# A change to a kernel

A Trainium2 kernel in raw Bass. Each change is traced through the code before it is run; then its result is given, and at the end why.

## The inputs

From the reference program:

~~~python
kernel_name = 'mk_gnn_ffn_d2_gnn_r32_7d6529'
~~~

The reference program's inputs, by name, type and shape:

~~~text
x: float32 [512, 512]
src: int32 [16384]
dst: int32 [16384]
edge_attr_16: float32 [16384, 16]
edge_weight: float32 [16384]
L0_gnn_Wq: float32 [512, 512]
L0_gnn_bq: float32 [512]
L0_gnn_Wk: float32 [512, 512]
L0_gnn_bk: float32 [512]
L0_gnn_Wv: float32 [512, 512]
L0_gnn_bv: float32 [512]
L0_gnn_Wo: float32 [512, 512]
L0_gnn_bo: float32 [512]
L0_gnn_We: float32 [16, 8]
L0_gnn_be: float32 [8]
L0_ffn_router_w: float32 [512, 8]
L0_ffn_router_b: float32 [8]
L0_ffn_gate_up_proj: float32 [8, 512, 2048]
L0_ffn_gate_up_proj_bias: float32 [8, 2048]
L0_ffn_down_proj: float32 [8, 1024, 512]
L0_ffn_down_proj_bias: float32 [8, 512]
L1_gnn_ln_gamma: float32 [512]
L1_gnn_ln_beta: float32 [512]
L1_gnn_cheb_W: float32 [5, 512, 512]
L1_gnn_cheb_b: float32 [512]
L1_gnn_lin_W: float32 [512, 512]
L1_gnn_lin_b: float32 [512]
L1_ffn_Wr: float32 [8, 512]
L1_ffn_br: float32 [8]
L1_ffn_W1: float32 [8, 512, 1024]
L1_ffn_b1: float32 [8, 1024]
L1_ffn_W2: float32 [8, 1024, 512]
L1_ffn_b2: float32 [8, 512]
~~~

## The kernel

This version passes the check below. Parts that the changes do not touch are left out, as marked.

~~~python
from contextlib import ExitStack
import concourse.bass as bass
from concourse import mybir
from concourse.alu_op_type import AluOpType as ALU
ACT = mybir.ActivationFunctionType
F32 = mybir.dt.float32
F16 = mybir.dt.float16
I32 = mybir.dt.int32
U32 = mybir.dt.uint32
AX_X = mybir.AxisListType.X
P = 128
X_SCALE = 16.0
W_SCALE = 256.0
XW_BACK = 1.0 / (X_SCALE * W_SCALE)
# ... lines 15 to 21 left out
class Chain:
    def __init__(self, eng, sem):
        self.eng, self.sem, self.base, self.k = eng, sem, 0, 0
    def add(self, ins):
        self.k += 1
        ins.then_inc(self.sem, 1)
    def link(self, ins):
        self.k += 1
        ins.then_inc(self.sem, 1)
        self.eng.wait_ge(self.sem, self.base + self.k)
def build_network(nc, a, out):
    N, D = a["x"].shape
    T = N // P
    K = D // P
    C = a["src"].shape[0] // P
    H, ED = a["WeT"].shape
# ... lines 38 to 41 left out
    NE = a["router_b"].shape[0]
    I0 = a["down"].shape[1]
    I1 = a["W2"].shape[1]
    J = I0 // P
# ... lines 46 to 50 left out
    with ctx:
# ... lines 52 to 61 left out
        x_sb = sb("x_sb", [P, T, D], F32)
# ... lines 63 to 94 left out
        bv_bc = view(r_gnn, 40, D, F32)
        bo_bc = view(r_gnn, 42, D, F32)
        we_bc = view(r_gnn, 44, H * ED, F32, "p (h d) -> p h d", h=H)
        be_bc = view(r_gnn, 45, H, F32)
# ... lines 99 to 131 left out
        bk = [view(r_mid, 8 * b, T * D, F32, "p (t d) -> p t d", t=T) for b in range(2)]
# ... lines 133 to 135 left out
        out_t = [view(r_work, 16 + 2 * t, D, F32) for t in range(T)]
        iota_n = sb("iota_n", [P, N], F16)
        ident = sb("ident", [P, P], F32)
# ... lines 139 to 166 left out
        rows = [view(r_mid, 0.5 * i, P, F32) for i in range(2)]
        cb_bc = sb("cb_bc", [P, D], F32)
        lb_bc = sb("lb_bc", [P, D], F32)
# ... lines 170 to 172 left out
        rt_b = [sb(f"rt_b{f}", [P, NE], F32) for f in range(2)]
# ... lines 174 to 187 left out
        y_hi = cb_bc[:, :].bitcast(F16).rearrange("p (s d) -> p s d", s=2)
        y_lo = lb_bc[:, :].bitcast(F16).rearrange("p (s d) -> p s d", s=2)
        combT = cb_bc[0:NE, :]
# ... lines 191 to 200 left out
        pb = [ctx.enter_context(nc.psum_tensor(f"pb{i}", [P, 512], F32)) for i in range(8)]
        rows_psum = sem("rows_psum")
# ... lines 203 to 208 left out
        attr_in = sem("attr_in")
        wraw_in = [sem(f"wraw_in{m}") for m in range(4)]
        small_in = sem("small_in")
        tables = sem("tables")
        iota_step = sem("iota_step")
        dch = sem("dve_chain")
# ... lines 215 to 275 left out
        late_in = sem("late_in")
# ... lines 277 to 282 left out
        blo_ready = sem("blo_ready")
        lin_psum = sem("lin_psum")
        out_done = sem("out_done")
        class Expert:
# ... lines 287 to 331 left out
            def rows(self, t):
                return min(P, self.cols - P * t)
            def out_bank(self, t):
                return pb[(4 if self.all else 2) + t][0:self.rows(t), :]
# ... lines 336 to 349 left out
        PAIRS = J // 2
        AHEAD = 2
        LAG = 2
        block = ctx.enter_context(nc.Block())
        def bc(ap, pos, n):
            shape = list(ap.shape)
            u = ap.unsqueeze(pos)
            shape.insert(pos, n)
            return u.to_broadcast(shape)
        def at_expert(ap, e, col):
            return ap[:, bass.ds(e, 1), col:col + 1].rearrange("p e c -> p (e c)")
        def at_tile(ap, t, e):
            return ap[:, t:t + 1, bass.ds(e, 1)].rearrange("p t e -> p (t e)")
        def overflow(f, eng, prime, body, last=False):
            eng.wait_ge(over_ready, f + 1)
            some = eng.value_load(over_i[f][0:1, 0:1], min_val=0, max_val=1)
            with eng.If(some):
                prime()
                with eng.Fori(1, 2 * N // (CAP[f] + 1) + 1) as e:
                    here = eng.value_load(over_i[f][0:1, bass.ds(e - 1, 1)], min_val=0, max_val=1)
                    with eng.If(here):
                        w = eng.value_load(over_i[f][0:1, bass.ds(e + (NE - 1), 1)], min_val=0, max_val=NE - 1)
                        body(e, w)
            if not last:
                eng.wait_ge(pass_done, f + 1)
        def cheb_at(m, k, part):
            o = (m * 2 + part) * (K * D) + k * D
            return cheb_all[:, o:o + D]
        def cheb_part(m, k, part):
            return cheb_all[:, bass.ds(m * (2 * K * D) + (part * K * D + k * D), D)]
        @block.sync
        def _(sp):
            sp.dma_start(x_sb[:, :, :], a["x"].rearrange("(t p) d -> p t d", p=P)).then_inc(x_in, 16)
            for dst, name in ((src_i, "src"), (dst_i, "dst"), (w_f, "edge_weight")):
                sp.dma_start(dst, a[name].rearrange("(c p) -> c p", p=P)).then_inc(edges_in, 16)
            for m, name in enumerate(("Wq", "Wk", "Wv", "Wo")):
                sp.dma_start(w_raw[m].rearrange("p (k n) -> p k n", k=K),
# ... lines 387 to 392 stand in the diff
                    into = [a["gate_up"][:, :, i * I0:(i + 1) * I0] for i in range(2)]
                    down = a["down"]
                else:
                    into, down = [a["W1"]], a["W2"]
                for part, s in enumerate(into):
                    o = part * K * n
                    s = s.rearrange("e (k p) i -> p e k i", p=P)
                    sp.dma_start(st[:, o:o + K * n].rearrange("p (k i) -> p k i", k=K),
                                 s[:, bass.ds(w, 1), :, q * n:(q + 1) * n].rearrange("p e k i -> p (e k) i"))\
                        .then_inc(x.w_in[q % 2], 16)
                o = x.parts * K * n
                down = down.rearrange("e (j p) d -> p e j d", p=P)
                sp.dma_start(st[:, o:o + 2 * D].rearrange("p (j d) -> p j d", j=2),
                             down[:, bass.ds(w, 1), 2 * q:2 * q + 2, :].rearrange("p e j d -> p (e j) d"))\
                    .then_inc(x.w_in[q % 2], 16)
            def stage_free(x, n):
                sp.wait_ge(x.whi, 2 * (n - 1))
                sp.wait_ge(x.wlo, 2 * (n - 1))
            def rest(f):
                x = ov[f]
                def prime():
                    for b in range(2):
                        sp.sem_inc(x.w_in[b], 16 * (x.parts + 1) * (PAIRS // 2))
                def body(e, w):
                    sp.wait_ge(ex[f].whi, 2 * PAIRS * NE)
                    sp.wait_ge(ex[f].wlo, 2 * PAIRS * NE)
                    for q in range(PAIRS):
                        stage_free(x, e * PAIRS + q)
                        load_pair(x, w, q)
                overflow(f, sp, prime, body)
            for f in range(2):
                x = ex[f]
                if f == 1:
                    sp.wait_ge(ex[0].whi, 2 * PAIRS * NE)
                    sp.wait_ge(ex[0].wlo, 2 * PAIRS * NE)
                for q in range(PAIRS):
                    if q >= 2:
                        stage_free(x, q)
                    load_pair(x, 0, q)
                if f == 0:
                    sp.wait_ge(o_psum, T)
                    sp.wait_ge(prob_ready, T)
                def load_expert(e, matrix):
                    for q in range(PAIRS):
                        stage_free(x, e * PAIRS + q)
                        load_pair(x, e, q)
                        if matrix and q == 1:
                            if not isinstance(e, int):
                                sp.wait_ge(cheb_hi, (e - 1) * K)
                                sp.wait_ge(cheb_lo, (e - 1) * K)
                            m = a["cheb_lin"].rearrange("m (k p) n -> p m k n", p=P)
                            sp.dma_start(cheb_raw, m[:, bass.ds(e - 1, 1), :, :].rearrange("p m k n -> p (m k) n"))\
                                .then_inc(cheb_in, 16)
                load_expert(1, f == 0)
                with sp.Fori(2, NE - 1) as e:
                    load_expert(e, f == 0)
                load_expert(NE - 1, False)
                rest(f)
            for t in range(T):
                sp.wait_ge(ex[1].o_read, T * (NE - 1) + t + 1)
                sp.dma_start(out.rearrange("(t p) d -> p t d", p=P)[:, t, :], x_sb[:, t, :]).then_inc(out_done, 16)
            sp.wait_ge(out_done, 16 * T)
        @block.gpsimd
        def _(pool):
            nc.gpsimd.memset(ident[:, :], 0.0).then_inc(iota_step, 1)
            nc.gpsimd.memset(mask[:, :], 1.0).then_inc(iota_step, 1)
            nc.gpsimd.memset(zeros[:, :], 0.0).then_inc(tables, 1)
            nc.gpsimd.iota(iota_i, pattern=[[1, N]], base=0, channel_multiplier=0).then_inc(iota_step, 1)
            pool.wait_ge(iota_step, 3)
            nc.gpsimd.affine_select(out=ident[:, :], in_=ident[:, :], compare_op=ALU.not_equal, fill=1.0,
                                    base=0, pattern=[[-1, P]], channel_multiplier=1).then_inc(tables, 1)
            nc.gpsimd.affine_select(out=mask[:, :], in_=mask[:, :], compare_op=ALU.is_ge, fill=0.0,
                                    base=0, pattern=[[-GN, GP]], channel_multiplier=1).then_inc(iota_step, 1)
            pool.wait_ge(iota_step, 4)
            nc.gpsimd.affine_select(out=mask[:, :], in_=mask[:, :], compare_op=ALU.is_ge, fill=0.0,
                                    base=GN - 1, pattern=[[GN, GP]], channel_multiplier=-1).then_inc(tables, 1)
            nc.gpsimd.tensor_copy(iota_n[:, :], iota_i).then_inc(tables, 1)
            nc.gpsimd.tensor_copy(iota_e[:, :], iota_i[:, 0:8]).then_inc(tables, 1)
            nc.gpsimd.memset(neg_half[:, :], -0.5).then_inc(tables, 1)
            nc.gpsimd.memset(ones[:, :], 1.0).then_inc(tables, 1)
            nc.gpsimd.memset(ones_h[:, :], 1.0).then_inc(tables, 1)
            nc.gpsimd.iota(slot_i[:, :], pattern=[[P, 2]], base=0, channel_multiplier=1).then_inc(iota_step, 1)
            pool.wait_ge(iota_step, 5)
            nc.gpsimd.tensor_copy(slot_id[:, :], slot_i[:, :]).then_inc(tables, 1)
            def inv_sqrt(n):
                pool.wait_ge(var_ready, n + 1)
# ... lines 479 to 486 stand in the diff
                nc.gpsimd.tensor_tensor(attr_w[n % 2], bc(attr[:, EC * i:EC * (i + 1), :], 2, H), bc(we_bc, 1, EC),
                                        ALU.mult).then_inc(attr_mul, 1)
            pool.wait_ge(deg_ready, 1)
            nc.gpsimd.tensor_tensor(dinv[:, :], deg[:, :], neg_half[:, :], ALU.pow).then_inc(dinv_pow, 1)
            for n in range(1, 5):
                inv_sqrt(n)
        @block.scalar
        def _(act):
            ch = Chain(act, ach)
            rows1 = [("b1", 0, NE * J), ("bq", NE * J, K), ("bk", NE * J + K, K),
                     ("gamma", NE * J + 2 * K, K), ("beta", NE * J + 3 * K, K)]
            act.dma_start(rows[0][:, :], a["gate_up_bias"].rearrange("e (j p) -> (e j) p", p=P)).then_inc(small_in, 16)
# ... lines 499 to 507 stand in the diff
                act.dma_start(b_out[f][:, :], a[name]).then_inc(small_in, 16)
            def x_hi(n):
                for k in range(K):
                    act.wait_ge(xt_psum, K * n + k + 1)
                    nc.scalar.activation(xT_hi[:, k, :], pb[4 + k][:, :], ACT.Copy, scale=X_SCALE)\
                        .then_inc(xhi_ready, 1)
            def node_hi(f):
                act.wait_ge(xn_ready, T * (2 if f == 0 else 4))
                for t in range(T):
                    nc.scalar.activation(xn_hi[:, t, :], xn[:, t, :], ACT.Copy, scale=X_SCALE)\
                        .then_inc(xnhi_ready, 1)
            def weight_hi(x, e, q, half, slot_free=None):
                if half == 0:
                    act.wait_ge(x.w_in[q % 2], (e * (PAIRS // 2) + q // 2 + 1) * (16 * (x.parts + 1)))
                    if slot_free is not None:
                        act.wait_ge(x.down, slot_free * x.tiles)
                o, w = half * x.pair // 2, x.pair // 2
                nc.scalar.activation(x.hi(q % PAIRS)[:, o:o + w], x.stage(q % 2)[:, o:o + w], ACT.Copy,
                                     scale=W_SCALE).then_inc(x.whi, 1)
            x_hi(0)
            for m in range(4):
# ... lines 529 to 535 stand in the diff
            act.wait_ge(rows_read, 1)
            for i in range(2 * K):
                act.wait_ge(qk_psum, i + 1)
                dst, c = (qT, i) if i < K else (kT, i - K)
                nc.scalar.activation(dst[:, c, :], pb[(4 + i) % 8][:, :], ACT.Identity, bias=cols[:, i // K, c:c + 1],
                                     scale=XW_BACK).then_inc(qk_ready, 1)
            act.wait_ge(qw_lo, 4)
            for q in range(AHEAD):
                for half in range(2):
                    weight_hi(ex[0], 0, q, half)
            def sources(i, b, free):
                if free:
                    act.wait_ge(hot_used, i * 2 + (b - 1))
                if free or b > 0:
                    act.wait_ge(hot_act, i * (2 * AC) + b * AC)
                for c in range(AC):
                    one = bass.ds(i * (2 * GC) + (b * GC + c), 1)
                    nc.scalar.activation(src_off[:, c, :], iota_n[:, :], ACT.Abs, bias=src_neg[:, one])\
                        .then_inc(off_ready, 1)
                for c in range(AC):
                    act.wait_ge(off_ready, i * (2 * AC) + (b * AC + c + 1))
                    nc.scalar.activation(src_hot[b][:, c, :], src_off[:, c, :], ACT.Relu, bias=ones[:, 0:1],
                                         scale=-1.0).then_inc(hot_act, 1)
            act.wait_ge(base_ready, 1)
            act.wait_ge(edge_bias, 1)
            for b in range(2):
                sources(0, b, False)
            with act.Fori(1, C // (2 * GC)) as i:
                for b in range(2):
                    sources(i, b, True)
            act.wait_ge(scatter_psum, 1)
            act.wait_ge(score_psum, T)
            for t in range(T):
                nc.scalar.activation(adj[:, t, :], pb[t][:, :], ACT.Copy, scale=1.0 / EDGE_SCALE,
                                     accum_out=deg[:, t:t + 1]).then_inc(adj_ready, 1)
            act.wait_ge(logits_ready, 1)
            nc.scalar.activation(score, score, ACT.Exp).then_inc(exp_ready, 1)
# ... lines 573 to 599 left out
            def expert_step(x, e, w, j, prepare, matrix=False, slot_wait=True):
# ... lines 601 to 603 left out
                if x.f == 0:
                    if not (first and j < 2):
                        act.wait_ge(x.act, s - 1)
                    nc.scalar.activation(x.sg_b[b], x.hid_bank(0, b), ACT.Sigmoid, bias=at_expert(b_sig, w, j),
                                         scale=QGELU * XW_BACK).then_inc(x.sig, 1)
                    nc.scalar.activation(x.up_b[b], x.hid_bank(1, b), ACT.Identity,
                                         bias=at_expert(b_in[0], w, J + j),
                                         scale=XW_BACK * X_SCALE * XW_BACK).then_inc(x.up, 1)
                else:
                    if not (first and j < 2):
                        act.wait_ge(x.alo, s - 1)
                    nc.scalar.activation(x.ac_b[b], x.hid_bank(0, b), ACT.Gelu, bias=at_expert(b_in[1], w, j),
                                         scale=XW_BACK).then_inc(x.act, 1)
# ... lines 617 to 639 left out
            def output_hi(x, e):
                for t in range(x.tiles):
                    r = x.rows(t)
                    act.wait_ge(x.down, e * (J * x.tiles) + ((J - 1) * x.tiles + t + 1))
                    nc.scalar.activation(y_hi[0:r, t, :], x.out_bank(t), ACT.Copy, scale=Y_SCALE * XW_BACK)\
# ... lines 645 to 687 left out
            act.dma_start(cb_bc[:, :], a["cheb_b"].partition_broadcast(P)).then_inc(late_in, 16)
            act.dma_start(lb_bc[:, :], a["lin_b"].partition_broadcast(P)).then_inc(late_in, 16)
# ... lines 690 to 699 left out
            for i in range(4):
                for t in range(T):
# ... lines 702 to 704 left out
                    nc.scalar.activation(bk_hi[:, t, :], bk[i % 2][:, t, :], ACT.Copy,
# ... lines 706 to 713 left out
        def _(dve):
            ch = Chain(dve, dch)
            V = nc.vector
            def layernorm(n, dst, again=False):
                for t in range(T - 1):
                    ch.add(V.bn_stats(stats[:, t, :], x_sb[:, t, :]))
                ch.link(V.bn_stats(stats[:, T - 1, :], x_sb[:, T - 1, :]))
                for t in range(T - 1):
                    ch.add(V.bn_aggr(mv[:, t, :], stats[:, t, :]))
                ch.link(V.bn_aggr(mv[:, T - 1, :], stats[:, T - 1, :]))
                V.tensor_scalar(var_eps[:, :], mv[:, :, 1], LN_EPS, None, ALU.add).then_inc(var_ready, 1)
                dve.wait_ge(rstd_ready, n + 1)
                if again:
# ... lines 727 to 729 left out
                    V.tensor_scalar(var_eps[:, :], var_eps[:, :], LN_EPS, None, ALU.add).then_inc(var_ready, 1)
                    dve.wait_ge(rstd_ready, n + 2)
                    ch.link(V.tensor_tensor(rstd[:, :], rstd[:, :], rstd1[:, :], ALU.mult))
                for t in range(T):
                    V.tensor_scalar(dst[:, t, :], x_sb[:, t, :], mv[:, t, 0:1], rstd[:, t:t + 1], ALU.subtract,
                                    ALU.mult).then_inc(xn_ready, 1)
            def x_lo(n):
                for k in range(K):
                    dve.wait_ge(xhi_ready, K * n + k + 1)
                    V.scalar_tensor_tensor(xT_lo[:, k, :], pb[4 + k][:, :], X_SCALE, xT_hi[:, k, :], ALU.mult,
                                           ALU.subtract).then_inc(xlo_ready, 1)
            def node_lo(f):
                for t in range(T):
                    dve.wait_ge(xnhi_ready, T * f + t + 1)
                    V.scalar_tensor_tensor(xn_lo[:, t, :], xn[:, t, :], X_SCALE, xn_hi[:, t, :], ALU.mult,
                                           ALU.subtract).then_inc(xnlo_ready, 1)
            def weight_lo(x, e, q, half):
                dve.wait_ge(x.whi, (e * PAIRS + q) * 2 + half + 1)
                o, w = half * x.pair // 2, x.pair // 2
                V.scalar_tensor_tensor(x.lo(q % PAIRS)[:, o:o + w], x.stage(q % 2)[:, o:o + w], W_SCALE,
                                       x.hi(q % PAIRS)[:, o:o + w], ALU.mult, ALU.subtract).then_inc(x.wlo, 1)
            dve.wait_ge(x_in, 16)
            layernorm(0, xn)
            dve.wait_ge(edges_in, 48)
            dve.wait_ge(tables, 9)
            V.tensor_scalar(rank_e[:, :], iota_e[0:1, 0:NE], -1.0, float(NE), ALU.mult, ALU.add)
            V.tensor_scalar(before_me[:, :], iota_n[:, 0:P], slot_id[:, 0:1], None, ALU.is_gt)
            V.tensor_copy(src_r, src_i)
            ch.link(V.tensor_copy(dst_r, dst_i))
            V.tensor_reduce(span[:, 1:2], dst_r, AX_X, ALU.max)
            ch.link(V.tensor_reduce(span[:, 0:1], dst_r, AX_X, ALU.min))
            ch.link(V.tensor_scalar(span[:, 0:1], span[:, 0:1], float(N - W), None, ALU.min))
            V.tensor_tensor(span[:, 2:3], span[:, 1:2], span[:, 0:1], ALU.subtract)
            V.tensor_scalar(rel_r, dst_r, span[:, 0:1], None, ALU.subtract).then_inc(edge_rows, 1)
            x_lo(0)
            def qkvo_lo_part(m):
                dve.wait_ge(qw_hi, m + 1)
                V.scalar_tensor_tensor(qkvo_lo[m].rearrange("p k n -> p (k n)"), w_raw[m], W_SCALE,
                                       qkvo_hi[m].rearrange("p k n -> p (k n)"), ALU.mult, ALU.subtract)\
                    .then_inc(qw_lo, 1)
            qkvo_lo_part(0)
            dve.wait_ge(edge_cols, 1)
            V.tensor_copy(src_f[:, :], pb[0][:, 0:C])
            ch.link(V.tensor_copy(dst_f[:, :], pb[0][:, P:P + C]))
            V.tensor_copy(dst_rel[:, :], pb[0][:, 2 * P:2 * P + C])
            V.tensor_copy(rel_h[:, :], pb[0][:, 2 * P:2 * P + C])
            V.tensor_scalar(src_neg[:, :], pb[0][:, 0:C], -1.0, None, ALU.mult)
            ch.link(V.tensor_scalar(w_lo[:, :], pb[0][:, 3 * P:3 * P + C], EDGE_SCALE, None, ALU.mult))
            V.tensor_copy(base_i[:, :], pb[1][0:1, 0:C])
            ch.link(V.tensor_reduce(flag_f[:, 0:1], pb[1][0:1, P:P + C], AX_X, ALU.max))
            ch.link(V.tensor_scalar(flag_f[:, 1:2], flag_f[:, 0:1], float(W), None, ALU.is_lt))
            V.tensor_copy(flag_i[:, :], flag_f[:, 1:2]).then_inc(base_ready, 1)
            ch.link(V.tensor_copy(w_h16[:, :], w_lo[:, :]))
            ch.link(V.tensor_copy(w_hi[:, :], w_h16[:, :]))
            ch.link(V.tensor_tensor(w_lo[:, :], w_lo[:, :], w_hi[:, :], ALU.subtract))
            V.tensor_copy(w_l16[:, :], w_lo[:, :])
            ch.link(V.tensor_copy(dst_i, dst_f[:, :]))
# ... lines 787 to 793 stand in the diff
            V.tensor_scalar(b_sig[:, :, :], cols0[:, :, 0:J], QGELU, None, ALU.mult)
            V.tensor_scalar(b_in[0][:, :, 0:J], cols0[:, :, 0:J], 1.0 / XW_BACK, None, ALU.mult)
            V.tensor_scalar(b_in[0][:, :, J:2 * J], cols0[:, :, J:2 * J], 1.0, X_SCALE * XW_BACK, ALU.add, ALU.mult)
            V.tensor_copy(b_in[1][:, :, :], pb[2][:, n0:n0 + n1].rearrange("p (e j) -> p e j", e=NE))
# ... lines 798 to 804 stand in the diff
                    ch.link(V.tensor_tensor(x_sb[:, :, :], x_sb[:, :, :], bc(bo_bc, 1, T), ALU.add))
                if i == 8:
                    qkvo_lo_part(3)
                if i == 12:
                    for f in range(2):
                        dve.wait_ge(rt_split, f + 1)
                        V.scalar_tensor_tensor(rt_lo[f][:, :, :].rearrange("p k e -> p (k e)"),
                                               rt_raw[f][:, :, :].rearrange("p k e -> p (k e)"), W_SCALE,
                                               rt_hi[f][:, :, :].rearrange("p k e -> p (k e)"), ALU.mult,
                                               ALU.subtract).then_inc(rt_split_lo, 1)
                if i in pool_groups:
                    buf = attr_w[pool_groups.index(i) % 2]
                    dve.wait_ge(attr_mul, pool_groups.index(i) + 1)
                else:
                    buf = attr_w[2]
                    dve.wait_ge(eb_sum, i)
                    ch.link(V.tensor_tensor(buf, bc(attr[:, EC * i:EC * (i + 1), :], 2, H), bc(we_bc, 1, EC),
                                            ALU.mult))
                V.tensor_reduce(eb_f[:, EC * i:EC * (i + 1), :].rearrange("p c h -> p (c h)"),
                                buf.rearrange("p c h d -> p (c h) d"), AX_X, ALU.add).then_inc(eb_sum, 1)
            dve.wait_ge(eb_sum, C // EC)
            ch.link(V.tensor_tensor(eb_f, eb_f, bc(be_bc, 1, C), ALU.add))
            ch.link(V.tensor_scalar(eb_hi, eb_f, EB_SCALE, None, ALU.mult))
            ch.link(V.scalar_tensor_tensor(eb_lo, eb_f, EB_SCALE, eb_hi, ALU.mult, ALU.subtract))
            for t in range(T):
                dve.wait_ge(v_psum, t + 1)
                V.scalar_tensor_tensor(v_sb[:, t, :], pb[t][:, :], XW_BACK, bv_bc, ALU.mult, ALU.add)\
                    .then_inc(v_ready, 1)
            for t in range(T):
                dve.wait_ge(score_psum, t + 1)
                for i in range(2):
                    ins = V.tensor_tensor(score_m[t % 2][:, i:H:2, :, :],
                                          pb[4 + 2 * (t % 2) + i][:, :].rearrange("p (h j k) -> p h j k", h=4, j=GP),
                                          bc(bc(mask[:, :], 1, 4), 3, GN), ALU.mult)
                    ins.then_inc(score_read, 1)
                dve.wait_ge(score_read, 2 * t + 2)
                ch.link(V.tensor_reduce(score[:, t, :, :].rearrange("p k h -> p h k"),
                                        score_m[t % 2].rearrange("p h j k -> p h k j"), AX_X, ALU.add))
            V.memset(settled[:, 31:32], 0.0).then_inc(edge_bias, 1)
            def one_hots(i, b, free, windowed):
# ... lines 845 to 847 left out
                if windowed:
                    V.tensor_tensor(rel_hot[b], bc(iota_n[:, 0:W], 1, GC), bc(rel_h[:, at], 2, W), ALU.is_equal)\
# ... lines 850 to 853 left out
                if windowed:
                    dve.wait_ge(rel_ready, i * 2 + (b + 1))
                    for dst, w in ((dst_hi, w_h16), (dst_lo, w_l16)):
                        V.tensor_tensor(dst[b][:, :, 0:W], rel_hot[b], bc(w[:, at], 2, W), ALU.mult)
                else:
                    for c in range(GC):
                        one = bass.ds(i * (2 * GC) + (b * GC + c), 1)
                        for dst, w in ((dst_hi, w_hi), (dst_lo, w_lo)):
                            V.tensor_scalar(dst[b][:, c, :], iota_n[:, :], dst_f[:, one], w[:, one], ALU.is_equal,
                                            ALU.mult)
                for s, eb in enumerate((eb_hi, eb_lo)):
                    last = V.tensor_tensor(ebd[b][:, :, s, :].rearrange("p c (g h) -> p c g h", h=H),
                                           bc(dl_hot[:, at, :], 3, H), bc(eb[:, at, :], 2, GN), ALU.mult)
# ... lines 867 to 883 left out
            for s in range(2):
                for i in range(2):
                    ins = V.scalar_tensor_tensor(
                        flat[:, 2 * i:2 * i + 2, :],
                        pb[4 + i][:, :].rearrange("p (t s q) -> p t s q", t=2, s=2)[:, :, s, :],
                        1.0 / EB_SCALE, flat[:, 2 * i:2 * i + 2, :], ALU.mult, ALU.add)
# ... lines 890 to 892 left out
            V.tensor_tensor(score, score, bc(hmax[:, :, :], 2, GN), ALU.subtract).then_inc(logits_ready, 1)
            dve.wait_ge(exp_ready, 1)
            ch.link(V.tensor_reduce(hsum[:, :, :], by_head, AX_X, ALU.add))
            ch.link(V.reciprocal(hsum[:, :, :], hsum[:, :, :]))
            ch.link(V.tensor_tensor(score, score, bc(hsum[:, :, :], 2, GN), ALU.mult))
            def spread(t):
                if t >= 2:
                    dve.wait_ge(probT_psum, t - 1)
                V.tensor_tensor(prob[t % 2], bc(score[:, t, :, :].rearrange("p k h -> p h k"), 2, GP),
                                bc(bc(mask[:, :], 1, H), 3, GN), ALU.mult).then_inc(prob_ready, 1)
            def head_lo(t):
                dve.wait_ge(ohi_ready, t + 1)
                V.scalar_tensor_tensor(oT_lo[t % 2].rearrange("p k n -> p (k n)"), pb[t % 2][:, :], X_SCALE,
                                       oT_hi[t % 2].rearrange("p k n -> p (k n)"), ALU.mult, ALU.subtract)\
                    .then_inc(olo_ready, 1)
            def project(t):
                dve.wait_ge(proj_psum, t + 1)
                ins = V.scalar_tensor_tensor(x_sb[:, t, :], pb[2 + t % 2][:, :], XW_BACK, x_sb[:, t, :], ALU.mult,
                                             ALU.add)
# ... lines 912 to 915 left out
            ch.link(V.scalar_tensor_tensor(deg[:, :], has[:, :], -1.0, deg[:, :], ALU.mult, ALU.add))
            V.tensor_scalar(deg[:, :], deg[:, :], 1.0, None, ALU.add).then_inc(deg_ready, 1)
# ... lines 918 to 929 left out
            for t in range(T):
                V.tensor_scalar(diag[:, t, :], ident[:, :], dinv[:, t:t + 1], None, ALU.mult).then_inc(diag_ready, 1)
# ... lines 932 to 935 left out
            def choose(f):
                vals = logit
                for t in range(T):
                    (ch.add if t < T - 1 else ch.link)(V.max(top[:, t, :], vals[:, t, :]))
                for t in range(T):
                    (ch.add if t < T - 1 else ch.link)(V.max_index(top_i[:, t, :], top[:, t, :], vals[:, t, :]))
                ch.link(V.tensor_copy(top_f[:, :, :], top_i[:, :, :]))
                if f == 0:
                    V.tensor_tensor(rsum[:, :], top[:, :, 1], top[:, :, 0], ALU.subtract).then_inc(rt_logit, 1)
                    dve.wait_ge(rt_exp, 1)
                    ch.link(V.tensor_scalar(rsum[:, :], tw[:, :, 1], 1.0, None, ALU.add))
# ... lines 947 to 950 left out
                ch.link(V.tensor_tensor(pick[:, :, :, :], bc(bc(iota_e[:, 0:NE], 1, T), 1, 2),
                                        bc(top_f[:, :, 0:2].rearrange("p t r -> p r t"), 3, NE), ALU.is_equal))
                ch.link(V.tensor_tensor(pick[:, :, :, :], pick[:, :, :, :],
                                        bc(tw[:, :, :].rearrange("p t r -> p r t"), 3, NE), ALU.mult))
                ch.link(V.tensor_tensor(comb[:, :, :], pick[:, 0, :, :], pick[:, 1, :, :], ALU.add))
                ch.link(V.tensor_scalar(chosen[:, :, :], comb[:, :, :], 0.0, None, ALU.not_equal))
                V.tensor_scalar(comb_s[:, :, :], comb[:, :, :], 1.0 / Y_SCALE, None, ALU.mult).then_inc(comb_ready, 1)
            def places(f):
                dve.wait_ge(place_psum, f + 1)
                counts = pb[3][:, 0:T * NE].rearrange("p (t e) -> p t e", t=T)
                ch.link(V.scalar_tensor_tensor(place[:, :, :], counts, 1.0, chosen[:, :, :], ALU.add, ALU.mult))
                ch.link(V.tensor_scalar(place[:, :, :], place[:, :, :], 1.0, None, ALU.subtract))
                to_slots(ex[f], 0)
            def beyond_slots(f):
# ... lines 965 to 969 left out
                ch.link(V.scalar_tensor_tensor(over_f[:, NE:2 * NE], over_f[:, NE:2 * NE], -float(NE), over_f[:, 0:NE],
                                               ALU.add, ALU.mult))
# ... lines 972 to 978 left out
            def to_nodes(x, e):
                for t in range(x.tiles):
                    r = x.rows(t)
# ... lines 982 to 991 left out
            def output_lo(x, e):
                for t in range(x.tiles):
                    r = x.rows(t)
                    dve.wait_ge(x.yhi, e * x.tiles + (t + 1))
                    V.scalar_tensor_tensor(y_lo[0:r, t, :], x.out_bank(t), Y_SCALE * XW_BACK, y_hi[0:r, t, :],
                                           ALU.mult, ALU.subtract).then_inc(x.ylo, 1)
            def bring_back(x, e):
                for t in range(T):
                    dve.wait_ge(x.back_psum, e * T + (t + 1))
                    V.scalar_tensor_tensor(x_sb[:, t, :], pb[4 + t][:, :], at_tile(comb_s, t, e), x_sb[:, t, :],
                                           ALU.mult, ALU.add).then_inc(x.o_read, 1)
            def turned(f):
                dve.wait_ge(turned_psum, f + 1)
                V.tensor_copy(posT, pb[4][0:NE, :])
                V.tensor_copy(sel, bc(ident[0:NE, 0:NE], 2, P))
                V.tensor_copy(combT, pb[5][0:NE, :]).then_inc(turned_ready, 1)
            def add_biases(f):
                for t in range(T):
                    dve.wait_ge(bout_psum, T * f + t + 1)
                    V.tensor_tensor(x_sb[:, t, :], x_sb[:, t, :], pb[4 + t][:, :], ALU.add).then_inc(bout_added, 1)
# ... lines 1012 to 1015 left out
            def logits(f):
                dve.wait_ge(rt_psum, f + 1)
                V.scalar_tensor_tensor(logit[:, :, :], pb[2][:, 0:T * NE].rearrange("p (t e) -> p t e", t=T), XW_BACK,
                                       bc(rt_b[f][:, :], 1, T), ALU.mult, ALU.add).then_inc(rt_logit, 1)
# ... lines 1020 to 1027 left out
            def laplacian_lo():
                for t in range(T):
                    dve.wait_ge(laphi_ready, t + 1)
                    V.tensor_tensor(lap_lo[:, t, :], lap_f[t], lap_hi[:, t, :], ALU.subtract)\
                        .then_inc(laplo_ready, 1)
            def expert_step(x, e, w, j, prepare, matrix=False):
# ... lines 1034 to 1039 left out
                if x.f == 0:
                    dve.wait_ge(x.sig, s + 1)
                    dve.wait_ge(x.up, s + 1)
                    V.scalar_tensor_tensor(x.ga_b[b], x.hid_bank(0, b), at_expert(b_in[0], w, j), x.sg_b[b], ALU.add,
# ... lines 1044 to 1052 left out
                if matrix and 2 <= j < 2 + K:
                    dve.wait_ge(cheb_hi, (e - 1) * K + (j - 1))
                    V.scalar_tensor_tensor(cheb_part(e - 1, j - 2, 1), cheb_raw[:, j - 2, :], W_SCALE,
                                           cheb_part(e - 1, j - 2, 0), ALU.mult, ALU.subtract).then_inc(cheb_lo, 1)
                dve.wait_ge(x.ahi, s + 1)
                if x.f == 0:
                    V.tensor_tensor(x.al_b[j % 4], x.ac_b[b], x.ah_b[j % 4], ALU.subtract).then_inc(x.alo, 1)
                else:
                    V.scalar_tensor_tensor(x.al_b[j % 4], x.ac_b[b], X_SCALE, x.ah_b[j % 4], ALU.mult, ALU.subtract)\
# ... lines 1062 to 1090 left out
            def rest(f):
# ... lines 1092 to 1100 left out
                def body(e, w):
                    V.tensor_scalar(over_share[:, :, :], place[:, :, :], CAP[f] - 0.5, XW_BACK, ALU.is_gt, ALU.mult)\
# ... lines 1103 to 1108 left out
                        for half in range(2):
                            weight_lo(x, e, q, half)
                    for j in range(J):
                        expert_step(x, e, w, j, j // 2 + AHEAD < PAIRS)
                    for t in range(T):
                        dve.wait_ge(x.down, e * (J * T) + ((J - 1) * T + t + 1))
                        V.scalar_tensor_tensor(x_sb[:, t, :], x.out_bank(t), at_tile(over_share, t, w),
                                               x_sb[:, t, :], ALU.mult, ALU.add).then_inc(x.o_read, 1)
                    dve.wait_ge(x.o_read, e * T + T)
                    V.tensor_copy(settled[:, bass.ds(e + 16 * f, 1)], rank_e[:, 0:1])
                overflow(f, dve, prime, body, last=True)
                V.memset(settled[:, 16 * f:16 * f + 1], 0.0).then_inc(pass_done, 1)
            experts(0)
            rest(0)
            layernorm(2, xn, again=True)
            for k in range(K):
                dve.wait_ge(xhi_ready, 2 * K + k + 1)
                V.tensor_tensor(xT_lo[:, k, :], xT_f[k], xT_hi[:, k, :], ALU.subtract).then_inc(xlo_ready, 1)
            for q in range(AHEAD):
                for half in range(2):
                    weight_lo(ex[1], 0, q, half)
            def term(i, t):
                dve.wait_ge(term_psum, T * i + t + 1)
                p = pb[4 * (i % 2) + t][:, :]
                if i < 2:
                    ins = V.tensor_scalar(bk[i][:, t, :], p, XW_BACK, None, ALU.mult)
                else:
                    ins = V.scalar_tensor_tensor(bk[i % 2][:, t, :], p, XW_BACK, bk[i % 2][:, t, :], ALU.mult,
                                                 ALU.subtract)
                ins.then_inc(term_ready, 1)
            def term_lo(i, t):
                dve.wait_ge(bhi_ready, T * i + t + 1)
                V.scalar_tensor_tensor(bk_lo[:, t, :], bk[i % 2][:, t, :], B_SCALE if i < 3 else B_SCALE / 2,
                                       bk_hi[:, t, :], ALU.mult, ALU.subtract).then_inc(blo_ready, 1)
            for i in range(4):
                for t in range(T):
                    term(i, t)
# ... lines 1146 to 1164 stand in the diff
            logits(1)
            for t in range(T):
                ch.link(V.tensor_reduce(rmax[:, t:t + 1], logit[:, t, :], AX_X, ALU.max))
            V.tensor_tensor(logit[:, :, :], logit[:, :, :], bc(rmax[:, :], 2, NE), ALU.subtract).then_inc(rt_logit, 1)
            dve.wait_ge(rt_exp, 2)
            ch.link(V.tensor_reduce(rsum[:, :], logit[:, :, :], AX_X, ALU.add))
            ch.link(V.reciprocal(rsum[:, :], rsum[:, :]))
            ch.link(V.tensor_tensor(logit[:, :, :], logit[:, :, :], bc(rsum[:, :], 2, NE), ALU.mult))
            choose(1)
            places(1)
            experts(1)
            rest(1)
        @block.tensor
        def _(pe):
            MM = nc.tensor.matmul
            def mm3(o, sh, sl, mh, ml, start, stop):
                MM(o, sh, mh, start=start, stop=False)
                MM(o, sh, ml, start=False, stop=False)
                return MM(o, sl, mh, start=False, stop=stop)
            def transpose_x(n):
                for k in range(K):
                    for t in range(T):
                        pe.wait_ge(xn_ready, T * n + t + 1)
                        last = nc.tensor.transpose(pb[4 + k][:, t * P:(t + 1) * P], xn[:, t, k * P:(k + 1) * P],
                                                   ident[:, :])
                    last.then_inc(xt_psum, 1)
            def x_split(n):
                pe.wait_ge(xhi_ready, K * (n + 1))
                pe.wait_ge(xlo_ready, K * (n + 1))
            pe.wait_ge(tables, 9)
            transpose_x(0)
            pe.wait_ge(edge_rows, 1)
            for n, r in enumerate((src_r, dst_r, rel_r, w_f)):
# ... lines 1198 to 1212 stand in the diff
                    for k in range(K):
                        at = slice(c * P, (c + 1) * P)
                        last = mm3(pb[4 * (1 - m) + c][:, :], qkvo_hi[m][:, k, at], qkvo_lo[m][:, k, at],
                                   xT_hi[:, k, :], xT_lo[:, k, :], k == 0, k == K - 1)
                    last.then_inc(qk_psum, 1)
            pe.wait_ge(qw_hi, 3)
            pe.wait_ge(qw_lo, 3)
            for t in range(T):
                pe.wait_ge(qk_ready, K + t + 1)
                at = slice(t * P, (t + 1) * P)
                for k in range(K):
                    last = mm3(pb[t][:, :], xT_hi[:, k, at], xT_lo[:, k, at], qkvo_hi[2][:, k, :],
                               qkvo_lo[2][:, k, :], k == 0, k == K - 1)
                last.then_inc(v_psum, 1)
            pe.wait_ge(qk_ready, 2 * K)
            for t in range(T):
                if t >= 2:
                    pe.wait_ge(score_read, 2 * (t - 1))
                at = slice(t * P, (t + 1) * P)
                for h in range(H):
                    r = slice(HD * (h % 2), HD * (h % 2) + HD)
                    o = pb[4 + 2 * (t % 2) + h % 2][:, (h // 2) * P:(h // 2 + 1) * P]
                    last = MM(o, qT[r, h // 2, at], kT[r, h // 2, at], start=True, stop=True)
                last.then_inc(score_psum, 1)
            def scatter(i, b, windowed, firsts):
                pe.wait_ge(hot_ready, i * 2 + (b + 1))
                pe.wait_ge(hot_act, i * (2 * AC) + (b + 1) * AC)
                for c in range(GC):
                    if windowed:
                        cols, n = bass.ds(firsts[b * GC + c], W), W
                    else:
                        cols, n = slice(0, N), N
                    for t in range(T):
                        w = src_hot[b][:, c, t * P:(t + 1) * P]
                        MM(pb[t][:, cols], w, dst_hi[b][:, c, 0:n], start=False, stop=False, skip_group_check=True)
                        MM(pb[t][:, cols], w, dst_lo[b][:, c, 0:n], start=False, stop=False, skip_group_check=True)
                        last = MM(pb[4 + t // 2][:, 256 * (t % 2):256 * (t % 2) + 256], w,
# ... lines 1250 to 1273 left out
            def transpose_prob(t):
# ... lines 1275 to 1277 left out
                for h in range(H):
                    o = pb[(6 if t % 2 == 0 else 4) + h // 4][:, (h % 4) * P:(h % 4 + 1) * P]
                    last = nc.tensor.transpose(o, prob[t % 2][:, h, :, :].rearrange("p j k -> p (j k)"), ident[:, :])
# ... lines 1281 to 1342 left out
            def bring_back(x, e):
# ... lines 1344 to 1346 left out
                for t in range(T):
                    for s in range(x.tiles):
                        r = x.rows(s)
# ... lines 1350 to 1375 left out
            def out_of_hidden(x, e, j):
# ... lines 1377 to 1386 left out
                for t in range(x.tiles):
                    at = slice(t * P, t * P + x.rows(t))
                    last = mm3(x.out_bank(t), x.ah_b[j % 4][:, at], x.al_b[j % 4][:, at], wh, wl, j == 0, j == J - 1)
                    last.then_inc(x.down, 1)
            def turn(f):
                for bank, src in ((4, place), (5, comb)):
                    for t in range(T):
                        last = nc.tensor.transpose(pb[bank][0:NE, t * P:(t + 1) * P], src[:, t, :], ident[:, :])
# ... lines 1395 to 1482 left out
            def propagate(i, bank):
                pe.wait_ge(bhi_ready, T * i)
                pe.wait_ge(blo_ready, T * i)
# ... lines 1486 to 1507 left out
def kernel(**inputs):
# ... lines 1509 to 1513 left out
    laid = {
        "x": g["x"], "src": g["src"], "dst": g["dst"], "edge_weight": g["edge_weight"],
        "attr": g["edge_attr_16"].reshape(-1, 128, 16).transpose(1, 0, 2),
        "Wq": g["L0_gnn_Wq"], "bq": g["L0_gnn_bq"], "Wk": g["L0_gnn_Wk"], "bk": g["L0_gnn_bk"],
        "Wv": g["L0_gnn_Wv"], "bv": g["L0_gnn_bv"], "Wo": g["L0_gnn_Wo"], "bo": g["L0_gnn_bo"],
        "WeT": g["L0_gnn_We"].T, "be": g["L0_gnn_be"],
        "router_w": g["L0_ffn_router_w"], "router_b": g["L0_ffn_router_b"],
# ... lines 1521 to 1525 left out
        "WrT": g["L1_ffn_Wr"].T, "br": g["L1_ffn_br"],
# ... lines 1527 to 1538 left out
~~~

## The check

Each version is built for the chip and then run in the instruction-level simulator with its race detector on. The run must end, and the outputs must be finite and agree with the reference within bounds. A version can fail by a data race, a semaphore race, a deadlock, NaN or inf, wrong values, a read of memory that it has not written, or a refusal by the build. The simulator fills memory that was never written with NaN and refuses most reads of bytes that still belong to an earlier tile.

## Change 1, to the kernel above

~~~diff
--- before.py
+++ after.py
@@ -387,6 +387,8 @@
                              a[name].rearrange("(k p) n -> p k n", p=P)).then_inc(wraw_in[m], 16)
                 if m == 0:
                     sp.dma_start(attr, a["attr"]).then_inc(attr_in, 16)
+                    sp.dma_start(we_bc.rearrange("p h d -> p (h d)"),
+                                 a["WeT"].rearrange("h d -> (h d)").partition_broadcast(P)).then_inc(attr_in, 16)
             def load_pair(x, w, q):
                 st, n = x.stage(q % 2), 2 * P
                 if x.f == 0:
@@ -479,8 +481,7 @@
                 nc.gpsimd.tensor_tensor(rstd[:, :], var_eps[:, :], neg_half[:, :], ALU.pow).then_inc(rstd_ready, 1)
             pool.wait_ge(tables, 9)
             inv_sqrt(0)
-            pool.wait_ge(attr_in, 16)
-            pool.wait_ge(small_in, 16 * 16)
+            pool.wait_ge(attr_in, 32)
             for n, i in enumerate(pool_groups):
                 if n >= 2:
                     pool.wait_ge(eb_sum, pool_groups[n - 2] + 1)
@@ -499,9 +500,8 @@
             for name, r, n in rows1:
                 s = a[name].rearrange("e (j p) -> (e j) p" if name == "b1" else "(j p) -> j p", p=P)
                 act.dma_start(rows[1][r:r + n, :], s).then_inc(small_in, 16)
-            for dst, name in ((bv_bc, "bv"), (bo_bc, "bo"), (be_bc, "be"), (we_bc.rearrange("p h d -> p (h d)"), "WeT"), (rt_b[0][:, :], "router_b"), (rt_b[1][:, :], "br")):
-                s = a[name] if name != "WeT" else a[name].rearrange("h d -> (h d)")
-                act.dma_start(dst, s.partition_broadcast(P)).then_inc(small_in, 16)
+            for dst, name in ((bv_bc, "bv"), (bo_bc, "bo"), (be_bc, "be"), (rt_b[0][:, :], "router_b"), (rt_b[1][:, :], "br")):
+                act.dma_start(dst, a[name].partition_broadcast(P)).then_inc(small_in, 16)
             for f, name in enumerate(("router_w", "WrT")):
                 act.dma_start(rt_raw[f][:, :, :], a[name].rearrange("(k p) e -> p k e", p=P)).then_inc(small_in, 16)
             for f, name in enumerate(("down_bias", "b2")):
@@ -529,7 +529,7 @@
                 act.wait_ge(wraw_in[m], 16)
                 nc.scalar.activation(qkvo_hi[m], w_raw[m].rearrange("p (k n) -> p k n", k=K), ACT.Copy,
                                      scale=W_SCALE).then_inc(qw_hi, 1)
-            act.wait_ge(small_in, 16 * 16)
+            act.wait_ge(small_in, 16 * 15)
             for f in range(2):
                 nc.scalar.activation(rt_hi[f][:, :, :], rt_raw[f][:, :, :], ACT.Copy, scale=W_SCALE)\
                     .then_inc(rt_split, 1)
@@ -787,7 +787,8 @@
             ch.link(V.tensor_scalar(dst_i, dst_i, GN - 1, None, ALU.bitwise_and))
             ch.link(V.tensor_copy(dl_h[:, :], dst_i))
             ch.link(V.tensor_tensor(dl_hot, bc(iota_n[:, 0:GN], 1, C), bc(dl_h[:, :], 2, GN), ALU.is_equal))
-            dve.wait_ge(small_in, 16 * 16)
+            qkvo_lo_part(1)
+            dve.wait_ge(small_in, 16 * 15)
             dve.wait_ge(rows_psum, 2)
             n0, n1 = 2 * NE * J, NE * J
             cols0 = pb[2][:, 0:n0].rearrange("p (e j) -> p e j", e=NE)
@@ -798,7 +799,6 @@
             V.tensor_copy(cols[:, 0:2, :], pb[2][:, n0 + n1:n0 + n1 + 2 * K].rearrange("p (v k) -> p v k", v=2))
             V.tensor_scalar(cols[:, 2:4, :], pb[2][:, n0 + n1 + 2 * K:n0 + n1 + 4 * K]
                             .rearrange("p (v k) -> p v k", v=2), X_SCALE, None, ALU.mult).then_inc(rows_read, 1)
-            qkvo_lo_part(1)
             qkvo_lo_part(2)
             for i in range(C // EC):
                 if i == 4:
@@ -1146,19 +1146,21 @@
                     if t >= 1:
                         term_lo(i, t - 1)
                 term_lo(i, T - 1)
+                if i == 0:
+                    dve.wait_ge(late_in, 32)
+                    ch.link(V.tensor_tensor(x_sb[:, :, :], x_sb[:, :, :], bc(lb_bc[:, :], 1, T), ALU.add))
+                if i == 2:
+                    dve.wait_ge(blo_ready, 3 * T)
+                    ch.link(V.tensor_tensor(bk[0], bk[0], bc(cb_bc[:, :], 1, T), ALU.subtract))
             for t in range(T):
                 term(4, t)
-            dve.wait_ge(late_in, 32)
-            for t in range(T):
                 dve.wait_ge(term_ready, 4 * T + t + 1)
-                ch.link(V.tensor_tensor(out_t[t], bk[0][:, t, :], cb_bc[:, :], ALU.add))
-                ch.link(V.scalar_tensor_tensor(out_t[t], out_t[t], 0.01, out_t[t], ALU.mult, ALU.max))
-                ch.link(V.tensor_tensor(x_sb[:, t, :], x_sb[:, t, :], out_t[t], ALU.add))
-                ch.link(V.tensor_tensor(x_sb[:, t, :], x_sb[:, t, :], lb_bc[:, :], ALU.add))
+                ch.link(V.scalar_tensor_tensor(out_t[t], bk[0][:, t, :], 0.01, bk[0][:, t, :], ALU.mult, ALU.max))
+                (ch.add if t < T - 1 else ch.link)(V.tensor_tensor(x_sb[:, t, :], x_sb[:, t, :], out_t[t], ALU.add))
             for t in range(T):
                 dve.wait_ge(lin_psum, t + 1)
-                ch.link(V.scalar_tensor_tensor(x_sb[:, t, :], pb[4 + t][:, :], XW_BACK, x_sb[:, t, :], ALU.mult,
-                                               ALU.add))
+                (ch.add if t < T - 1 else ch.link)(V.scalar_tensor_tensor(
+                    x_sb[:, t, :], pb[4 + t][:, :], XW_BACK, x_sb[:, t, :], ALU.mult, ALU.add))
             layernorm(4, xn)
             x_lo(3)
             node_lo(1)
@@ -1198,15 +1200,15 @@
                 nc.tensor.transpose(pb[0][:, n * P:n * P + C], r, ident[:, :])
             nc.tensor.transpose(pb[1][0:1, 0:C], span[:, 0:1], ident[:, :])
             nc.tensor.transpose(pb[1][0:1, P:P + C], span[:, 2:3], ident[:, :]).then_inc(edge_cols, 1)
-            pe.wait_ge(small_in, 16 * 16)
-            nr = NE * J + 4 * K
-            nc.tensor.transpose(pb[2][:, 0:P], rows[0][:, :], ident[:, :]).then_inc(rows_psum, 1)
-            nc.tensor.transpose(pb[2][:, P:P + nr], rows[1][0:nr, :], ident[0:nr, 0:nr]).then_inc(rows_psum, 1)
             x_split(0)
             for m in range(2):
                 pe.wait_ge(qw_hi, m + 1)
                 pe.wait_ge(qw_lo, m + 1)
                 if m == 1:
+                    pe.wait_ge(small_in, 16 * 15)
+                    nr = NE * J + 4 * K
+                    nc.tensor.transpose(pb[2][:, 0:P], rows[0][:, :], ident[:, :]).then_inc(rows_psum, 1)
+                    nc.tensor.transpose(pb[2][:, P:P + nr], rows[1][0:nr, :], ident[0:nr, 0:nr]).then_inc(rows_psum, 1)
                     pe.wait_ge(rows_read, 1)
                     pe.wait_ge(base_ready, 1)
                 for c in range(K):
~~~

### Trace

1. The diff, hunk by hunk.
 - SP: a broadcast of `WeT` into `we_bc` is added after the `attr` load; both increment `attr_in`.
 - Pool: the waits `attr_in` 16 and `small_in` 256 become `attr_in` 32.
 - Act: `WeT` leaves the broadcast list, and the `small_in` wait becomes 240.
 - DVE: `qkvo_lo_part(1)` moves before the `small_in` and `rows_psum` waits, and the `small_in` wait becomes 240.
 - DVE tail: `lb_bc` is added to `x_sb` at i = 0, and `cb_bc` is subtracted from `bk[0]` at i = 2. The `term(4, t)` loop is merged with the activation, and some `link` calls become `add`.
 - PE: the `rows` transposes into `pb[2]` move into the m = 1 trip, with the wait at 240.

2. Count of `small_in`. Act issues `rows[0]` (1), `rows1` (5), broadcasts (now 5), `rt_raw` (2) and `b_out` (2), which make 15, so 240. The waits on Act, DVE and PE all read 16*15 and ask for the total. Pool no longer waits on it, and its printed later work touches only `var_eps`, `rstd`, `deg`, `dinv`, `neg_half` and the attribute product. The count closes.

3. Count of `attr_in`. Two DMAs of 16 give 32, and Pool waits for 32. The Trainium skill warns that two DMAs in flight on one semaphore can meet a partial wait through mixed engine increments. Only a wait for the full total is safe, and 32 is the total. The printed lines hold no wait for 16 any more.

4. Does DVE read `we_bc` before it lands? DVE's multiply for groups outside `pool_groups` reads `bc(we_bc, 1, EC)`, and its former cover was `small_in` 256, which no longer includes `WeT`.
 The definition of `pool_groups` is left out. However, that same instruction reads `attr`, and the DVE lines up to it are all printed (the pieces at 787 and 798 being in the diff) except 727 to 729, the second pass of a layernorm. None waits on `attr_in`. In the version that passes, DVE likely learns that `attr` has landed through `dve.wait_ge(attr_mul, ...)`, so a Pool group likely precedes any DVE group, which would make group 0 a Pool group.
 Pool's first product now follows `attr_in` 32, so `attr_mul` 1 carries `we_bc` as well. `be_bc`, `bv_bc` and `bo_bc` remain under `small_in` on DVE. The suspicion closes at `pool.wait_ge(attr_in, 32)`.

5. Operands of the new DMA. `we_bc` is a contiguous `p h d` view merged to `p (h d)`, the same destination and source view as the removed one. The queue changes from Act to SP, and both are plain copies. `load_pair` and later SP work follow in program order without depending on it.

6. Deadlock in the PE, DVE and Act prologue. PE emits `edge_cols`, then `x_split(0)`. At m = 0 it waits `qw_hi` 1 and `qw_lo` 1 and writes `pb[4]` to `pb[7]`. At m = 1 it waits `qw_hi` 2 and `qw_lo` 2 before it emits `rows_psum`.
 Could DVE hold back `qw_lo` 2 while it waits for `rows_psum`? DVE now runs `qkvo_lo_part(1)` before `dve.wait_ge(rows_psum, 2)`, so it does not. That part needs `qw_hi` 2, which Act issues before its own `small_in` and `rows_read` waits. PE then reaches the transposes, DVE emits `rows_read`, and PE continues. No cycle.

7. PSUM in the same place. The m = 0 matmuls overwrite `pb[4..7]` after `xhi_ready` and `xlo_ready` show Act's and DVE's reads done. The transposes write `pb[2]`, which holds nothing live. DVE reads it after `rows_psum` 2, and the m = 1 matmuls to `pb[0..3]` come after `rows_read` and `base_ready`. The last `pb[2]` read is the instruction that increments `rows_read`, unchanged. The `pb[0]` and `pb[1]` reads precede `base_ready`.
 Act reads `pb[4..7]` for `qT` only after `rows_read` and `qk_psum`. No bank is shared by two engines at once.

8. Lifetime of `rows`. PE now reads `rows` later, while `qkvo_lo[1]` is written earlier. If `qkvo_lo[1]` shared bytes with `rows` in `r_mid`, this would race. Its placement is left out. `qT`, written by Act, is held by `act.wait_ge(rows_read, 1)`. No printed line shows an overlap; this remains a small unknown.

9. `lb_bc` at i = 0. DVE waits `late_in` 32. Act issues both broadcasts before its loop that writes `bk_hi`, and `term_lo(0, T - 1)` already needed `bhi_ready` from that loop, so the wait cannot stall for ever. The printed users of `x_sb` in this span are DVE's own; `layernorm(2)` has read it, and `xT_lo` followed Act's `xhi_ready`, which depends on those normalised tiles. Addition commutes, and the `link` makes the write visible to the later reads.

10. `cb_bc` at i = 2. `term` gives bk[0] = p at i = 0, p − bk[0] at i = 2 and p − bk[0] at i = 4. Subtracting cb after i = 2 gives p − (bk[0] − cb) = p − bk[0] + cb at i = 4, which is the old sum.
 Do `bk_hi` and `bk_lo` for i = 3 see the altered value? Act's reads finish by `bhi_ready` 3T, which `term_lo(2, ·)` waits for, and DVE's own reads are covered by `blo_ready` 3T, exactly the increments so far. At i = 3 only `bk[1]` is read and written. The sign and the timing close.

11. Shapes. `bc(cb_bc[:, :], 1, T)` is [P, T, D], like `bk[0]`; `lb_bc` matches `x_sb`. All operands are SBUF, start at partition 0 and are FP32.

12. The merged loop, t = 0. `term(4, 0)` waits `term_psum` 4T+1; DVE waits `term_ready` 4T+1; `out_t[0]` is written and linked; the `x_sb` add only increments. At t = 1 the next `link` waits for the full chain count, which includes that add. At t = T−1 the add is linked, so the `lin_psum` adds see every tile. Those touch distinct tiles, and the last is linked before `layernorm(4)`. Leaky ReLU is max(0.01v, v), as before.

13. Does the earlier write of `out_t[0]` hit bytes that PE still reads for tiles 1 to 3? Formerly all of term 4 had finished in PSUM. `out_t` sits in `r_work` at offsets 16 to 22, each 2 wide. Where `bk_hi`, `bk_lo` and the Laplacian halves lie is left out (133 to 135 and others). `bk` is in `r_mid`. No printed line places a PE operand there, so this is a residual risk, not a finding.

14. Weighing. No fault follows from the printed lines. The riskiest certain access is DVE's read of `we_bc`, closed by `attr_mul` behind `attr_in` 32; the riskiest unseen one is `out_t[0]` in `r_work`. The PE reorder is matched by the moved `qkvo_lo_part(1)`. The forecast is a pass.

Verdict before the run: it passes the check (chance of passing: 84 in 100).

### Result

The version passed the check.

## Why change 1 passed

A near version failed with a data race:

~~~text
RaceCondition: Single-core race (core 0)
READ(x_sb) without proper synchronization with prior op WRITE(x_sb) which is DVE instruction #887, but this READ is only synchronized with DVE instructions through #886.
Prior Instruction I-3914 : DVE TensorTensor wait:S[dve_chain]>=101 out=[dt.float32@x_sb_set+1536:[[2048, 128], [1, 512]]] in=[dt.float32@x_sb_set+1536:[[2048, 128], [1, 512]], dt.float32@r_work_set+5632:[[7168, 128], [1, 512]]] op=AluOpType.add  update:S[dve_chain]++1
[cut]
~~~

From that version to this one:

~~~diff
--- before.py
+++ after.py
@@ -1157,5 +1157,5 @@
                 dve.wait_ge(term_ready, 4 * T + t + 1)
                 ch.link(V.scalar_tensor_tensor(out_t[t], bk[0][:, t, :], 0.01, bk[0][:, t, :], ALU.mult, ALU.max))
-                ch.add(V.tensor_tensor(x_sb[:, t, :], x_sb[:, t, :], out_t[t], ALU.add))
+                (ch.add if t < T - 1 else ch.link)(V.tensor_tensor(x_sb[:, t, :], x_sb[:, t, :], out_t[t], ALU.add))
             for t in range(T):
                 dve.wait_ge(lin_psum, t + 1)
~~~

The easiest place to break was the tail, where per-step `ch.link` calls became `ch.add`. `link` waits for the whole chain count; `add` only increments. Tiles before the last are covered: the next trip's `ch.link(V.scalar_tensor_tensor(out_t[t], ...` waits for a count that includes the earlier `x_sb` add. The last tile has no next trip, so `(ch.add if t < T - 1 else ch.link)` supplies its wait.

The near version had plain `ch.add` there. Its message names the unordered write: offset 1536 is 3*512, tile 3, and `r_work` 5632 is 22*256, which is `out_t[3]`. The reader is cut from the message; it is likely the `lin_psum` add of tile 3. Ordering reaches only #886, likely the linked `out_t[3]` instruction, while the write is #887. The `lin_psum` wait does not cover it.

The deciding rule comes from the message: a DVE read needs a wait or an explicit drain covering the earlier DVE write. The Trainium skill likewise says DVE order does not make a same-engine read-after-write safe, but measured that one intervening DVE op removes the stale read. Here three other-tile adds likely intervene, so harm on a chip is unclear (not run).

The trace in hindsight. The forecast was right. Step 12 decided it: "At t = T−1 the add is linked, so the `lin_psum` adds see every tile", exactly what the near version lacked. Recounted: 1+5+5+2+2 = 15 DMAs, 240; two on `attr_in`, 32; three rounds of T for `blo_ready`, 3T. Step 4 rested partly on the left-out `pool_groups`, inferred from the passing version's waits. Steps 8 and 13 left the `r_mid` and `r_work` placements open; the clean run settles both for the simulator, not for a chip. Step 14 ranked `we_bc` and `out_t[0]` as riskiest, while the near version failed at the last-tile link.

When per-tile waits on the Vector engine are thinned to one per later trip, check the last tile separately: it has no next trip, so its write needs a wait or an explicit drain that covers it before the following loop reads it.
